# A change to a kernel

A Trainium2 kernel in raw Bass. Each change is traced through the code before it is run; then its result is given, and at the end why.

## The inputs

From the reference program:

~~~python
kernel_name = 'mk_xattn_ffn_d2_seqx_r8_7acc7f'
~~~

The reference program's inputs, by name, type and shape:

~~~text
x: float32 [8, 256, 128]
ctx_1024: float32 [8, 256, 128]
mask_Bx16xS2_ik1: int32 [8, 16, 256]
L0_xattn_Wq: float32 [128, 128]
L0_xattn_bq: float32 [128]
L0_xattn_Wk: float32 [128, 128]
L0_xattn_bk: float32 [128]
L0_xattn_Wv: float32 [128, 128]
L0_xattn_bv: float32 [128]
L0_ffn_W_router: float32 [128, 8]
L0_ffn_b_router: float32 [8]
L0_ffn_W1: float32 [8, 128, 512]
L0_ffn_b1: float32 [8, 512]
L0_ffn_W2: float32 [8, 512, 128]
L0_ffn_b2: float32 [8, 128]
L1_xattn_w_q: float32 [1024, 128]
L1_xattn_w_k: float32 [1024, 128]
L1_xattn_w_v: float32 [1024, 128]
L1_xattn_w_o: float32 [128, 1024]
L1_ffn_W_gate: float32 [128, 8]
L1_ffn_Wg: float32 [8, 128, 352]
L1_ffn_Wu: float32 [8, 128, 352]
L1_ffn_Wd: float32 [8, 352, 128]
~~~

## The kernel

This version passes the check below. Parts that the changes do not touch are left out, as marked.

~~~python
from contextlib import ExitStack
import numpy as np
import concourse.bass as bass
import concourse.mybir as mybir
from concourse.alu_op_type import AluOpType as ALU
F32, F32R, BF16 = mybir.dt.float32, mybir.dt.float32r, mybir.dt.bfloat16
I32, U32 = mybir.dt.int32, mybir.dt.uint32
ACT = mybir.ActivationFunctionType
AX = mybir.AxisListType.X
P = 128
B, S, D, H = 8, 256, 128, 16
QT = S // P
T = B * S
TT = T // P
# ... lines 15 to 17 left out
G = H // HB
M1 = H // 2
E, TOPK = 8, 2
F0, F1 = 512, 352
# ... lines 22 to 28 stand in the diff
NOWHERE = 5000
EPS = 1e-5
MASKED0 = float(2 ** 30)
MASKED1 = 1e30
# ... lines 33 to 37 left out
for _name, _w in (("ident", P), ("cq", 1), ("ck", 1), ("part1", 1), ("part2", 1), ("one8", E),
                  ("choice", E), ("region", E), ("lots", T // P), ("tile", NTILE), ("dest", TT * TOPK)):
# ... lines 40 to 76 left out
def program(nc, a, out):
    xs = [nc.dram_tensor(f"dispatch{n}", (ROWS, PAY), F32, kind="Internal").ap() for n in range(2)]
    yc = [nc.dram_tensor(f"results{n}", (TOPK * T, D), F32, kind="Internal").ap() for n in range(2)]
    with ExitStack() as ctx:
        def sb(name, shape, dt=F32):
            return ctx.enter_context(nc.sbuf_tensor(name, shape, dt))
        ps = ctx.enter_context(nc.psum_tensor("ps", [P, 8, 512], F32))
# ... lines 84 to 90 left out
        b1t = sb("b1t", [P, E, C0])
        stage = sb("stage", [P, 2, 1024])
        w_up = sb("w_up", [P, E * 2 * 2 * F1], F32R)
        w_dn = sb("w_dn", [P, E * C0 * D])
# ... lines 95 to 111 left out
        hot = sb("hot", [P, QT, TOPK, E], BF16)
# ... lines 113 to 116 left out
        dlt = sb("dlt", [P, TT])
        den = sb("den", [P, TT])
        hp = sb("hp", [P, QT, TOPK, E])
        sloti = sb("sloti", [P, 2, QT, TOPK], U32)
# ... lines 121 to 132 stand in the diff
        chib = sb("chib", [P, 2, S], F32R)
        ex = chib[:, :, :].rearrange("p r (l n) -> p r l n", l=2)
        dsti = sb("dsti", [P, 4], U32)
        mx1 = sb("mx1", [P, 2, 2, 3])
# ... lines 137 to 143 left out
        ident = cst("ident")
# ... lines 145 to 152 left out
        b2_bc = work[:, 12288:13312]
# ... lines 154 to 171 left out
        xt = work[:, 0:4 * PAY].rearrange("p (r n) -> p r n", r=4)
        he = work[:, 1024:2048].rearrange("p (r n) -> p r n", r=2)
        ht = work[:, 2048:3072].rearrange("p (r n) -> p r n", r=2)
        hb = work[:, 3072:4096].rearrange("p (r n) -> p r n", r=2)
        ye = work[:, 4096:4096 + 4 * D].rearrange("p (r n) -> p r n", r=4)
        sg = work[:, 5120:5120 + 2 * F1].rearrange("p (r n) -> p r n", r=2)
        yfin = work[:, 8192:12288].rearrange("p (c t d) -> p c t d", c=TOPK, t=TT)
        once = """consts_in bias_in xa_in xb_in wv_in wr_in wo_in b1_in b2_in mask_in
            st_in0 st_in1 wqk_in wqk_hi he_pad wqk_split wup_split st_split w2_in wd_in
            cb_ready mask_clear mask_ones mask_ready v0_clear v0_ready bias_chain bias_ready blank_set blank_ready slots_blank0 slots_blank1
            qk_chi v_evac a_psum a_max mt_psum qm_ready b_psum b_exp ot_psum o_rec o_mul mx_clear seen_set
            s_psum s_max s_nb s_exp s_rec s_norm pt_psum pt_evac v1_evac op_psum wl_hi wl_split up_in0 up_in1 up_hi up_lo fin_in0 fin_in1 fin_in2 fin_in3 fin_one fin_sum out_done
            passed_sp passed_ve passed_po ln0_stats rs0_ready ve_chain ve_root""".split()
        twice = dict(ctx_in0=64, ctx_in1=64, ctx_hi=B, ctx_split=B, ln_stats0=0, ln_stats1=4 * B, rs_chain0=0, rs_chain1=13 * (B - 1), rs_ready0=0, rs_ready1=B - 1, xn_ready=B, xt_psum=B, x_hi=B, x_split=B,
# ... lines 186 to 196 stand in the diff
        block = ctx.enter_context(nc.Block())
        def settle(eng):
            eng.sem_inc(s[{nc.sync: "passed_sp", nc.vector: "passed_ve"}.get(eng, "passed_po")], 1)
        def no(b):
            return 2 * b[0] + b[1]
        def par(b):
            return b[1] % 2
        def half(b):
            return b[0] + b[1] // 2
        def off(b, d):
            return (b[0], b[1] + d)
        def tno(t):
            return 4 * t[0] + t[1]
        def tq(t):
            return t[0] + t[1] // 4
        def pipeline(prologue, body, epilogue):
            prologue()
            for k in range(B):
                body((0, k), k < B - 1, k > 0)
            epilogue((0, B - 1))
        def pieces(b):
            q0 = {0: 0, 5: 4, 6: 8, 7: 12}.get(no(b)) if isinstance(b[0], int) else None
            return [] if q0 is None else list(range(q0, q0 + 4))
        def piece_parts(q):
            return stage[:, q % 2, 0:F1], w_up[:, 2 * q * F1:(2 * q + 1) * F1], w_up[:, (2 * q + 1) * F1:(2 * q + 2) * F1]
# ... lines 222 to 249 stand in the diff
            sp.dma_start(cf[:, :], a["cf"]).then_inc(s["consts_in"], 16)
            sp.dma_start(brow, a["brow"].to_broadcast([3, NB])).then_inc(s["bias_in"], 16)
            sp.dma_start(ct[:, 0, :], a["ctxT"][:, 0:S]).then_inc(s["ctx_in0"], 16)
# ... lines 253 to 255 left out
            sp.dma_start(x_sb[:, 4:TT, :], a["x"][4 * P:T, :].rearrange("(t p) d -> p t d", p=P)).then_inc(s["xb_in"], 16)
            sp.dma_start(wr[:, 0, :], a["wr0"]).then_inc(s["wr_in"], 16)
            sp.dma_start(wr[:, 1, :], a["wr1"]).then_inc(s["wr_in"], 16)
            sp.dma_start(b1t[:, :, :], a["b1t"]).then_inc(s["b1_in"], 16)
            sp.dma_start(b2_bc[:, :], a["b2"].to_broadcast([P, E * D])).then_inc(s["b2_in"], 16)
            sp.dma_start(wo1[:, :, :], a["wo1"]).then_inc(s["wo_in"], 16)
            sp.wait_ge(s["blank_ready"], 1)
            for l in range(2):
                sp.dma_start(xs[l][ROWS - P:ROWS, :], blank[:, :]).then_inc(s[f"slots_blank{l}"], 16)
            sp.dma_start(w_dn[:, :], a["w2"]).then_inc(s["w2_in"], 16)
# ... lines 266 to 269 left out
            for k in range(2, B):
                context(0, (0, k))
            def tiles(l):
                sp.wait_ge(*after(l, "ends_ready", 1))
                for e in range(E):
                    row = sp.value_load(ends_i[0:1, l, e:e + 1], min_val=e * REGION, max_val=e * REGION + T)
                    sp.dma_start(xs[l][bass.ds(row, P), :], blank[:, :]).then_inc(s[f"slots_blank{l}"], 16)
                sp.wait_ge(s[f"slots_blank{l}"], 16 * (1 + E))
# ... lines 278 to 300 stand in the diff
                results(0, (0, k))
                sp.dma_start(ct[:, k, :], a["ctxT"][:, k * S:(k + 1) * S]).then_inc(s[f"ctx_in{k}"], 16)
            sp.dma_start(w_dn[:, 0:E * C1 * D], a["wd"]).then_inc(s["wd_in"], 16)
            for k in range(2, B):
                sp.wait_ge(*after(0, "comb", k - 1))
# ... lines 306 to 309 left out
            for q in range(4):
                for ch in range(TOPK):
# ... lines 312 to 314 left out
        def _(pe):
            m = ps[:, 7, :]
            def transpose_x(l, c, free):
# ... lines 318 to 320 left out
                for t in range(QT):
                    tr = pe.transpose(m[:, t * P:(t + 1) * P], xn[:, par(c), t, :], ident)
                tr.then_inc(s["xt_psum"], 1)
            def project0(c, u):
# ... lines 325 to 336 left out
                for gi in range(2):
# ... lines 338 to 341 left out
                    mm = pe.matmul(o, sel[:, g * P:(g + 1) * P], maskb[:, no(c), :], start=False, stop=True)
                mm.then_inc(s["qk_psum"], 1)
            def values0(c):
                pe.wait_ge(*after(0, "qk_ready", 4 * no(c) + 3))
                for t in range(QT):
                    o = ps[:, 4, t * P:(t + 1) * P]
                    pe.matmul(o, ct[:, par(c), t * P:(t + 1) * P], wv0[:, :], start=True, stop=False)
                    mm = pe.matmul(o, cstb("ones"), cstb("bv"), start=False, stop=True)
                mm.then_inc(s["v_psum"], 1)
# ... lines 351 to 375 left out
            def transpose_max(c, gp):
                pe.wait_ge(s["a_max"], H * no(c) + 8 * gp + 8)
                for t in range(QT):
                    tr = pe.transpose(m[:, t * P:(t + 1) * P], mx0[:, gp, t, :], ident)
                tr.then_inc(s["mt_psum"], 1)
            def mix0(b, g):
# ... lines 382 to 388 left out
                for t in range(QT):
                    for j in range(HB):
                        h = HB * g + j
                        mm = pe.matmul(ps[32 * j:32 * j + 32, 6, (g % 2) * S:(g % 2 + 1) * S], v0[:, par(b), t, h, :],
# ... lines 393 to 395 left out
            def untranspose0(b):
                pe.wait_ge(*after(0, "pv_evac", 2 * no(b) + 2))
                for t in range(QT):
                    for g in range(G):
                        tr = pe.transpose(ps[:, 6 + t, g * P:(g + 1) * P], ot0[:, par(b), g, t * P:(t + 1) * P], ident)
                tr.then_inc(s["ot_psum"], 1)
            def transpose_t2(l, b, free):
# ... lines 403 to 405 left out
                for t in range(QT):
                    tr = pe.transpose(m[:, t * P:(t + 1) * P], pay[:, par(b), t, 0, 0:D], ident)
                tr.then_inc(s["t2_psum"], 1)
            def logits(l, b, free):
# ... lines 410 to 412 left out
                for t in range(QT):
                    o = m[:, t * E:(t + 1) * E]
                    mm = pe.matmul(o, xnt[:, t * P:(t + 1) * P], wr[:, l, :], start=True, stop=bool(l))
                    if l == 0:
                        mm = pe.matmul(o, cstb("ones"), cstb("br"), start=False, stop=True)
                mm.then_inc(s["lg_psum"], 1)
            def prefix(l, b, free):
# ... lines 420 to 430 left out
                mm = pe.matmul(m[:, E:QT * E], ones, hots[:, 0, :], start=False, stop=True, skip_group_check=True)
                if last:
                    o = m[:, QT * E:(QT + 1) * E]
                    pe.matmul(o, ones, seen[:, par(b), :], start=False, stop=False, skip_group_check=True)
                    for t in range(QT):
                        mm = pe.matmul(o, ones, hots[:, t, :], start=False, stop=(t == QT - 1), skip_group_check=True)
                mm.then_inc(s["pfx_psum"], 1)
            pe.wait_ge(s["consts_in"], 16)
            def body0(b):
                c, c2, d = off(b, 1), off(b, 2), off(b, -1)
                for n in range(H):
# ... lines 442 to 449 left out
                    if n == 2 and ahead(b, -1):
                        if ahead(b, 0):
                            pe.wait_ge(s["qm_ready"], 2 * no(b) + 2)
                        else:
                            pe.wait_ge(*after(0, "hp_done", no(d)))
# ... lines 455 to 488 left out
            batches(body0)
            def experts(l):
                pe.wait_ge(*after(l, "table_ready", 1))
# ... lines 492 to 537 stand in the diff
                if u == 0:
                    pe.wait_ge(*after(1, "x_split", no(c) + 1))
                if u == 4:
                    pe.wait_ge(*after(1, "ctx_split", no(c) + 1))
                for k in range(2):
                    for n, (i, j) in enumerate(((0, 0), (1, 0), (0, 1))):
                        mm = pe.matmul(ps[:, bank, k * S:(k + 1) * S], w1p[:, w, i, (mm_ + k) * P:(mm_ + k + 1) * P],
                                       hl[:, par(c), w, j, :], start=(n == 0), stop=(n == 2))
                mm.then_inc(s["qk_psum"], 1)
# ... lines 547 to 550 left out
            def values1(c, n, free, bank=7):
                t, hf = divmod(n, 2)
                pe.wait_ge(*free)
                for k, (i, j) in enumerate(((0, 0), (1, 0), (0, 1))):
                    mm = pe.matmul(ps[:, bank, :], hl[:, par(c), 1, i, t * P:(t + 1) * P], w1p[:, 2, j, hf * 512:(hf + 1) * 512],
                                   start=(k == 0), stop=(k == 2))
                mm.then_inc(s["v_psum"], 1)
# ... lines 558 to 575 left out
            def turn1(b, pp, first):
# ... lines 577 to 580 left out
                for e in range(2):
                    for k in range(3):
                        tr = pe.transpose(ps[:, 4 + e, k * P:(k + 1) * P], p1[:, pp % 2, e, k * P:(k + 1) * P], ident)
                tr.then_inc(s["pt_psum"], 1)
            def mix1(b, pp, first):
# ... lines 586 to 591 left out
                c0 = (pp % 2) * S
# ... lines 593 to 595 left out
                for e in range(2):
                    mm = pe.matmul(ps[64 * e:64 * e + 64, 6, c0 + P:c0 + S],
                                   v1[:, par(b), 1, (2 * pp + e) * DK1:(2 * pp + e + 1) * DK1],
                                   pt1[:, pp % 2, e, S:3 * P], start=False, stop=True, skip_group_check=True)
                mm.then_inc(s["pv_psum"], 1)
            def output1(b, free):
                pe.wait_ge(*free)
                pe.wait_ge(*after(1, "pv_evac", 4 * no(b) + 4))
                for t in range(QT):
                    for k in range(M1):
                        mm = pe.matmul(m[:, t * P:(t + 1) * P], ot1[:, k, t * P:(t + 1) * P], wo1[:, k, :],
# ... lines 607 to 680 left out
        def _(act):
# ... lines 682 to 684 left out
            def x_high(l, c):
                act.wait_ge(*after(l, "xt_psum", no(c) + 1))
                act.activation(hl[:, par(c), 0, 0, :], m[:, 0:S], ACT.Copy).then_inc(s["x_hi"], 1)
# ... lines 688 to 693 left out
            def values_out0(c):
# ... lines 695 to 697 left out
                act.activation(v0[:, par(c), :, :, 0:DK0], ps[:, 4, 0:S].rearrange("p (t h n) -> p t h n", t=QT, h=H),
                               ACT.Copy).then_inc(s["v_evac"], 1)
# ... lines 700 to 704 left out
            def take_out0(b, hf):
                act.wait_ge(*after(0, "pv_psum", 4 * no(b) + 2 * hf + 2))
                act.activation(ot0[:, par(b), 2 * hf:2 * hf + 2, :], ps[:, 6, :].rearrange("p (g n) -> p g n", g=2),
                               ACT.Copy).then_inc(s["pv_evac"], 1)
            def t2_out(l, b):
                act.wait_ge(*after(l, "t2_psum", no(b) + 1))
                act.activation(xnt[:, :], m[:, 0:S], ACT.Copy).then_inc(s["t2_evac"], 1)
# ... lines 712 to 715 left out
            act.activation(wqk[:, :, 0, :], stage[:, 0, :].rearrange("p (w n) -> p w n", w=2), ACT.Copy).then_inc(s["wqk_hi"], 1)
            act.wait_ge(s["mask_in"], 16)
            act.wait_ge(s["mask_clear"], 1)
            act.activation(maskb[0:H, :, :], maskraw, ACT.Copy).then_inc(s["mask_ready"], 1)
# ... lines 720 to 739 left out
            x_high(0, (0, 0))
            low_base((0, 0), 0)
            low_base((0, 0), 1)
# ... lines 743 to 766 stand in the diff
            experts(0)
            def qk_out(c, u, bank=7):
                act.wait_ge(*after(1, "qk_psum", 8 * no(c) + u + 1))
                dst = (kt1 if u // 4 else qt1)[:, par(c), 2 * (u % 4):2 * (u % 4) + 2, :]
                act.activation(dst, ps[:, bank, :].rearrange("p (k n) -> p k n", k=2), ACT.Copy).then_inc(s["qk_ready"], 1)
            def v_out(c, n, bank=7):
                t, hf = divmod(n, 2)
                act.wait_ge(*after(1, "v_psum", 4 * no(c) + n + 1))
                act.activation(v1[:, par(c), t, hf * 512:(hf + 1) * 512], ps[:, bank, :], ACT.Copy).then_inc(s["v1_evac"], 1)
            def load_piece(q):
                if q:
                    act.wait_ge(s["wl_split"] if q == 1 else s["up_lo"], 3 if q == 1 else q - 1)
                act.dma_start(stage[:, q % 2, 0:F1], a["wgu"][:, q * F1:(q + 1) * F1]).then_inc(s[f"up_in{q % 2}"], 16)
            act.wait_ge(s["wl_split"], 3)
            load_piece(0)
            def exps1(b, pp, first):
# ... lines 783 to 787 left out
                for e in range(2):
                    bk = ps[:, 2 * (pp % 2) + e, :]
                    for t, cols in ((0, slice(0, P)), (1, slice(P, 3 * P))):
                        ac = act.activation(p1[:, pp % 2, e, cols], bk[:, cols], ACT.Exp, scale=SC1,
                                            bias=nb1[:, pp % 2, e, t:t + 1], accum_out=rs1[:, pp % 2, e, t:t + 1])
                ac.then_inc(s["s_exp"], 1)
            def take_out1(b, k, first=False):
# ... lines 795 to 797 left out
                act.activation(ot1[:, 2 * k:2 * k + 2, :], ps[:, 6, :].rearrange("p (k n) -> p k n", k=2),
                               ACT.Copy).then_inc(s["pv_evac"], 1)
# ... lines 800 to 849 left out
        def _(ve):
# ... lines 851 to 938 left out
            def choose(l, b, parts=range(4)):
# ... lines 940 to 954 left out
                if 3 in parts:
                    ve.wait_ge(*after(l, "hot_done", n + 1))
                    need(ve, *after(l, "seen_done", 2 * n))
                    ve.tensor_tensor(hots[:, :, :], hot[:, :, 0, :], hot[:, :, 1, :], ALU.add).then_inc(s["hots_done"], 1)
            def weight_gap(l):
                ve.wait_ge(*after(l, "top_done", 2 * B))
                ve.tensor_tensor(dlt[:, :], top[:, :, 1], top[:, :, 0], ALU.subtract).then_inc(s["diff_done"], 1)
            def weigh(l):
                w = wts[:, l, :, :]
                ve.wait_ge(*after(l, "exp_done", 1))
                ve.tensor_scalar(den[:, :], edl[:, :], 1.0, None, ALU.add).then_inc(s["wts_den"], 1)
# ... lines 966 to 968 left out
                ve.tensor_tensor(w[:, :, 1], edl[:, :], w[:, :, 0], ALU.mult).then_inc(s["wts_done"], 1)
                ve.wait_ge(*after(l, "wts_done", 1))
            def place(l, b):
# ... lines 972 to 974 left out
                ve.tensor_tensor(hp[:, :, :, :], hot[:, :, :, :], pos[:, :, None, :].broadcast_to([P, QT, TOPK, E]),
                                 ALU.mult).then_inc(s["hp_done"], 1)
                ve.wait_ge(*after(l, "hp_done", n + 1))
                with nc.allow_low_precision(reason="slots are whole numbers"):
                    ve.tensor_reduce(sloti[:, par(b), :, :], hp[:, :, :, :], AX, ALU.add).then_inc(s["slot_ready"], 1)
            def table(l):
                k = 0
                def link(op):
                    nonlocal k
                    k += 1
                    op.then_inc(s["table"], 1)
                    ve.wait_ge(*after(l, "table", k))
                one = slice(0, 1)
                total = m[one, QT * E:(QT + 1) * E]
                ve.tensor_copy(ends_i[:, l, :], total).then_inc(s["ends_ready"], 1)
                link(ve.tensor_tensor(cnt[:, :], total, cst("region")[one, :], ALU.subtract))
                link(ve.tensor_tensor(lots[:, :, :], cnt[:, :, None].broadcast_to([1, E, T // P]),
                                      cst("lots")[one, None, :].broadcast_to([1, E, T // P]), ALU.is_gt))
                link(ve.tensor_reduce(ntl[:, :], lots[:, :, :], AX, ALU.add))
                link(ve.tensor_tensor_scan(ends[:, :], cst("one8")[one, :], ntl[:, :], 0.0, ALU.mult, ALU.add))
                link(ve.tensor_tensor(past[:, :, :], cst("tile")[one, :, None].broadcast_to([1, NTILE, E]),
                                      ends[:, None, :].broadcast_to([1, NTILE, E]), ALU.is_ge))
                link(ve.tensor_reduce(which[:, :], past[:, :, :], AX, ALU.add))
                link(ve.tensor_tensor(pastn[:, :, :], past[:, :, :], ntl[:, None, :].broadcast_to([1, NTILE, E]), ALU.mult))
                link(ve.tensor_reduce(before[:, :], pastn[:, :, :], AX, ALU.add))
                link(ve.tensor_tensor(before[:, :], cst("tile")[one, :], before[:, :], ALU.subtract))
                link(ve.tensor_scalar(before[:, :], before[:, :], float(P), None, ALU.mult))
                link(ve.scalar_tensor_tensor(out=before[:, :], in0=which[:, :], scalar=float(REGION), in1=before[:, :],
# ... lines 1003 to 1010 stand in the diff
                        link(ve.scalar_tensor_tensor(out=packf[:, :], in0=part, scalar=float(8 ** j), in1=packf[:, :],
                                                     op0=ALU.mult, op1=ALU.add))
                ve.tensor_copy(tile_e[:, l, :], packf[:, :]).then_inc(s["table_ready"], 1)
                ve.wait_ge(*after(l, "table_ready", 1))
            def split_bias(cols):
                x, h, o = brow[:, cols], browh[:, cols], brow_out[:, cols]
                link(ve.tensor_copy(h, x))
                link(ve.scalar_tensor_tensor(out=x, in0=h, scalar=cst("part1")[split3, :], in1=x, op0=ALU.mult, op1=ALU.add))
                link(ve.tensor_copy(h, x))
                ve.scalar_tensor_tensor(out=o, in0=h, scalar=cst("part2")[split3, :], in1=x, op0=ALU.mult,
                                        op1=ALU.add).then_inc(s["bias_ready"], 1)
# ... lines 1022 to 1062 left out
            ve.memset(whichp[:, :], 0.0).then_inc(s["mx_clear"], 1)
# ... lines 1064 to 1067 left out
            for part in range(2):
                for k in range(4):
                    stats0(k, part)
                ve.wait_ge(s["ln0_stats"], 4 * (part + 1))
# ... lines 1072 to 1077 left out
            ve.tensor_tensor(wqk[:, :, 1, :], stage[:, 0, :].rearrange("p (w n) -> p w n", w=2), wqk[:, :, 0, :],
                             ALU.subtract).then_inc(s["wqk_split"], 1)
# ... lines 1080 to 1096 left out
            batches(body0)
            def experts(l):
                if l == 0:
                    ve.wait_ge(s["b1_in"], 16)
# ... lines 1101 to 1141 stand in the diff
            experts(0)
            def combine(l, c):
                ve.wait_ge(*after(l, f"y_in{par(c)}", 32 * (half(c) + 1)))
                for ch in range(TOPK):
                    for t in range(QT):
                        w = wts[:, l, QT * no(c) + t, ch:ch + 1]
                        op = ve.scalar_tensor_tensor(out=tokens(c, t), in0=ybuf[:, par(c), ch, t, :], scalar=w,
                                                     in1=tokens(c, t), op0=ALU.mult, op1=ALU.add)
                    if ch == 0:
                        op.then_inc(s["comb_one"], 1)
                        ve.wait_ge(*after(l, "comb_one", no(c) + 1))
                op.then_inc(s["comb"], 1)
                ve.wait_ge(*after(l, "comb", no(c) + 1))
# ... lines 1155 to 1157 left out
            def row_max1(b, pp, first):
# ... lines 1159 to 1168 left out
                ve.tensor_scalar(nb1[:, r, :, :], mx1[:, r, :, 0:2], -SC1, None, ALU.mult).then_inc(s["s_nb"], 1)
# ... lines 1170 to 1182 left out
            def attend1(b):
                ve.wait_ge(s["op_psum"], no(b) + 1)
                for t in range(QT):
                    ve.tensor_tensor(tokens(b, t), tokens(b, t), m[:, t * P:(t + 1) * P], ALU.add).then_inc(s["x_add"], 1)
# ... lines 1187 to 1255 left out
        def _(po):
# ... lines 1257 to 1320 left out
            po.tensor_scalar(seen[:, 0, :], cst("region"), 1.0 / P, None, ALU.mult).then_inc(s["seen_set"], 1)
            context_split(0, (0, 1))
            norm_in0((0, 1))
            had = [0, 0]
# ... lines 1325 to 1327 left out
            def split_piece(src, n, q, more):
                if more:
                    load(q + 1, src, n)
                po.wait_ge(s[f"st_in{q % 2}"], 16 * had[q % 2])
# ... lines 1332 to 1335 left out
                po.tensor_tensor(lo, st, hi, ALU.subtract).then_inc(s["wup_split"], 1)
# ... lines 1337 to 1345 left out
            def send(l, b):
                po.wait_ge(*after(l, "pay_dest", 2 * no(b) + 2))
                po.wait_ge(*after(l, "pay_copy", no(b) + 1))
                po.wait_ge(*after(l, "slot_ready", no(b) + 1))
                for t in range(QT):
                    for ch in range(TOPK):
                        po.indirect_dma_start(xs[l], bass.IndirectOffsetOnAxis(ap=sloti[:, par(b), t, ch:ch + 1], axis=0),
                                              pay[:, par(b), t, ch, :], None, bounds_check=ROWS - 1,
                                              oob_is_err=False).then_inc(s[f"sent{par(b)}"], 16)
# ... lines 1355 to 1358 left out
            def body0(b):
# ... lines 1360 to 1375 left out
                if ahead(b, -1):
                    count_seen(0, off(b, -1))
                    send(0, off(b, -1))
                if no(b) == B - 1:
                    for w in range(2):
                        po.dma_start(stage[:, w, :], a["w1p"][:, w * 1024:(w + 1) * 1024]).then_inc(s[f"st_in{w}"], 16)
                        had[w] += 1
            po.wait_ge(s["slots_blank0"], 16)
# ... lines 1384 to 1409 stand in the diff
                n = 8 * no(b) + pp
                r = pp % 2
                po.wait_ge(s["s_rec"], n + 1)
                po.tensor_tensor(p1[:, r, :, 0:P], p1[:, r, :, 0:P], rc1[:, r, :, 0:1].broadcast_to([P, 2, P]), ALU.mult)
                po.tensor_tensor(p1[:, r, :, P:3 * P], p1[:, r, :, P:3 * P], rc1[:, r, :, 1:2].broadcast_to([P, 2, 2 * P]),
                                 ALU.mult).then_inc(s["s_norm"], 1)
            def body1(b, more, behind):
                for pp in range(M1):
                    norm1(b, pp)
                    if pp == 2 and more:
                        inverse_root(1, off(b, 2), 0)
# ... lines 1421 to 1434 left out
            po.tensor_scalar(seen[:, 0, :], cst("region"), 1.0 / P, None, ALU.mult).then_inc(s["seen_set"], 1)
# ... lines 1436 to 1490 left out
~~~

## The check

Each version is built for the chip and then run in the instruction-level simulator with its race detector on. The run must end, and the outputs must be finite and agree with the reference within bounds. A version can fail by a data race, a semaphore race, a deadlock, NaN or inf, wrong values, a read of memory that it has not written, or a refusal by the build. The simulator fills memory that was never written with NaN and refuses most reads of bytes that still belong to an earlier tile.

## Change 1, to the kernel above

~~~diff
--- before.py
+++ after.py
@@ -22,7 +22,8 @@
 C0 = F0 // P
 C1 = -(-F1 // P)
 FP1 = C1 * P
-NTILE = 40
+NTILE = 39
+WORDS = -(-NTILE // 4)
 REGION = T + P
 ROWS = E * REGION + P
 PAY = D + 1
@@ -121,12 +122,12 @@
         cnt = sb("cnt", [1, E])
         ntl = sb("ntl", [1, E])
         ends = sb("ends", [1, E])
-        whichp = sb("whichp", [1, NTILE + 8])
-        which = whichp[:, 3:3 + NTILE]
-        packf = sb("packf", [1, NTILE // 4 + 1])
+        whichp = sb("whichp", [1, 4 * WORDS])
+        which = whichp[:, 0:NTILE]
+        packf = sb("packf", [1, WORDS])
         before = sb("before", [1, NTILE])
         ends_i = sb("ends_i", [1, 2, E], I32)
-        tile_e = sb("tile_e", [1, 2, NTILE // 4 + 1], I32)
+        tile_e = sb("tile_e", [1, 2, WORDS], I32)
         tile_row = sb("tile_row", [1, 2, NTILE], I32)
         rec0 = sb("rec0", [P, QT, H])
         att0 = sb("att0", [P, QT, H, DK0])
@@ -186,11 +187,11 @@
                      qk_psum=4 * B, qk_ready=4 * B, v_psum=B, pv_psum=4 * B, pv_evac=2 * B, x_add=B,
                      pay_ready=B, pay_dest=2 * B, pay_copy=B, t2_psum=B, t2_evac=B, lg_psum=B, top_done=2 * B, idx_done=2 * B,
                      hot_done=B, hots_done=B, seen_done=2 * (B - 1), diff_done=1, exp_done=1, wts_den=1, wts_one=1, wts_done=1, pfx_psum=B,
-                     hp_done=B, slot_ready=B, sent0=256, sent1=256, table=19, table_ready=1, ends_ready=1,
+                     hp_done=B, slot_ready=B, sent0=256, sent1=256, table=17, table_ready=1, ends_ready=1,
                      e_x=NTILE, e_xhi=NTILE, e_xlo=NTILE, e_h=NTILE, e_hs=0, e_hcopy=NTILE, e_ht=NTILE,
-                     e_htev=NTILE, e_y=NTILE, e_yev=NTILE, e_dst=NTILE, comb_one=B, comb=B, y_in0=128, y_in1=128)
+                     e_htev=2 * NTILE, e_y=NTILE, e_yev=NTILE, e_dst=NTILE, comb_one=B, comb=B, y_in0=128, y_in1=128)
         for k in range(4):
-            twice.update({f"xe_in{k}": 4 * NTILE, f"es_out{k}": 4 * NTILE})
+            twice.update({f"xe_in{k}": 16 * len(range(k, NTILE, 4)), f"es_out{k}": 16 * len(range(k, NTILE, 4))})
         s = {n: ctx.enter_context(nc.semaphore(n)) for n in [*once, *twice]}
         def after(l, name, count):
             return s[name], count + l * twice[name]
@@ -222,28 +223,15 @@
         def ahead(b, d):
             return not isinstance(b[0], int) or 0 <= no(b) + d < B
         def need(eng, sem, count):
-            if not (isinstance(count, int) and count <= 0):
+            if count > 0:
                 eng.wait_ge(sem, count)
         def batches(body):
             for k in range(-1, B + 1):
                 body((0, k))
-        def steps(eng, step, begin=lambda i: None):
-            table = begin(0)
-            for k in range(4):
-                step((0, k), k, table)
-            with eng.Fori(1, NTILE // 4) as i:
-                table = begin(i)
-                for k in range(4):
-                    step((i, k), 4, table)
-            table = begin(NTILE // 4)
-            for k in range(3):
-                step((0, NTILE + k), NTILE + k, table)
-        def experts_of(eng, l, i):
-            return eng.value_load(tile_e[0:1, l, bass.ds(i, 1)], min_val=0, max_val=8 ** 6 - 1)
-        def expert(table, t, d):
-            return (table >> (3 * (t[1] % 4 - d + 3))) & 7
-        def live(known, d):
-            return known - d >= 0 and (known < NTILE or known - d < NTILE)
+        def word_of(eng, l, t):
+            return eng.value_load(tile_e[0:1, l, t // 4:t // 4 + 1], min_val=0, max_val=8 ** 4 - 1)
+        def expert(word, t):
+            return (word >> (3 * (t % 4))) & 7
         @block.sync
         def _(sp):
             sp.dma_start(x_sb[:, 0:4, :], a["x"][0:4 * P, :].rearrange("(t p) d -> p t d", p=P)).then_inc(s["xa_in"], 16)
@@ -278,23 +266,20 @@
                 sp.wait_ge(*after(l, "table_ready", 1))
                 sp.wait_ge(*after(l, "sent0", 16 * QT * TOPK * B // 2))
                 sp.wait_ge(*after(l, "sent1", 16 * QT * TOPK * B // 2))
-                for k in range(4):
-                    row = sp.value_load(tile_row[0:1, l, k:k + 1], min_val=0, max_val=ROWS - P)
+                for t in range(NTILE):
+                    k = t % 4
+                    if t >= 4:
+                        sp.wait_ge(*after(l, "e_x", t - 3))
+                        sp.wait_ge(*after(l, "e_dst", t - 3))
+                    row = sp.value_load(tile_row[0:1, l, t:t + 1], min_val=0, max_val=ROWS - P)
                     sp.dma_start(xt[:, k, :], xs[l][bass.ds(row, P), :]).then_inc(s[f"xe_in{k}"], 16)
-                with sp.Fori(1, NTILE // 4) as i:
-                    for k in range(4):
-                        sp.wait_ge(*after(l, "e_x", 4 * i + k - 3))
-                        sp.wait_ge(*after(l, "e_dst", 4 * i + k - 3))
-                        settle(sp)
-                        row = sp.value_load(tile_row[0:1, l, bass.ds(4 * i + k, 1)], min_val=0, max_val=ROWS - P)
-                        sp.dma_start(xt[:, k, :], xs[l][bass.ds(row, P), :]).then_inc(s[f"xe_in{k}"], 16)
             def results(l, c):
                 for ch in range(TOPK):
                     src = yc[l][ch * T + no(c) * S:ch * T + (no(c) + 1) * S, :].rearrange("(t p) d -> p t d", p=P)
                     sp.dma_start(ybuf[:, par(c), ch, :, :], src).then_inc(s[f"y_in{par(c)}"], 16)
             def all_out(l):
                 for k in range(4):
-                    sp.wait_ge(*after(l, f"es_out{k}", 16 * (NTILE // 4)))
+                    sp.wait_ge(*after(l, f"es_out{k}", 16 * len(range(k, NTILE, 4))))
             tiles(0)
             all_out(0)
             for k in range(2):
@@ -492,46 +477,48 @@
                 pe.wait_ge(s["up_lo" if l else "wup_split"], 2 * E if l else E)
                 pe.wait_ge(s["wd_in" if l else "w2_in"], 16)
                 pe.wait_ge(*after(l, "hp_done", B))
-                if l == 1:
+                if l:
                     pe.wait_ge(s["he_pad"], 1)
                 cc, ff = (C1, F1) if l else (C0, F0)
-                def step(t, known, table):
-                    e_up = expert(table, t, 1) if live(known, 1) else None
-                    e_dn = expert(table, t, 3) if live(known, 3) else None
-                    if live(known, 0):
-                        pe.wait_ge(*after(l, f"xe_in{t[1] % 4}", 16 * (tq(t) + 1)))
-                        if known:
-                            pe.wait_ge(*after(l, "e_xlo", tno(t)))
-                        pe.transpose(ps[:, 0, 0:P], xt[:, t[1] % 4, 0:D], ident).then_inc(s["e_x"], 1)
-                    if live(known, 1):
-                        u = off(t, -1)
-                        pe.wait_ge(*after(l, "e_xlo", tno(u) + 1))
-                        if known > 2:
-                            pe.wait_ge(*after(l, "e_hcopy", tno(u) - 1))
+                e = []
+                for t in range(NTILE + 3):
+                    if t < NTILE:
+                        if t % 4 == 0:
+                            word = word_of(pe, l, t)
+                        e.append(expert(word, t))
+                        pe.wait_ge(*after(l, f"xe_in{t % 4}", 16 * (t // 4 + 1)))
+                        if t:
+                            pe.wait_ge(*after(l, "e_xlo", t))
+                        pe.transpose(ps[:, 0, 0:P], xt[:, t % 4, 0:D], ident).then_inc(s["e_x"], 1)
+                    u = t - 1
+                    if 0 <= u < NTILE:
+                        pe.wait_ge(*after(l, "e_xlo", u + 1))
+                        if u >= 2:
+                            pe.wait_ge(*after(l, "e_hcopy", u - 1))
                         for half_ in range(2 if l else 1):
-                            bk = 1 + 2 * par(u) + half_ if l else 1 + par(u)
+                            bank = 1 + 2 * (u % 2) + half_ if l else 1 + u % 2
                             for n, (i, j) in enumerate(((0, 0), (1, 0), (0, 1))):
-                                w = w_up[:, bass.ds(e_up * (ff * (4 if l else 2)) + (2 * half_ + j) * ff, ff)]
-                                mm = pe.matmul(ps[:, bk, 0:ff], ex[:, par(u), i, :], w, start=(n == 0), stop=(n == 2))
+                                w = w_up[:, bass.ds(e[u] * (ff * (4 if l else 2)) + (2 * half_ + j) * ff, ff)]
+                                mm = pe.matmul(ps[:, bank, 0:ff], ex[:, u % 2, i, :], w, start=(n == 0), stop=(n == 2))
                         mm.then_inc(s["e_h"], 1)
-                    if live(known, 2):
-                        u = off(t, -2)
-                        pe.wait_ge(*after(l, "e_hcopy", tno(u) + 1))
-                        if known > 3:
-                            pe.wait_ge(*after(l, "e_htev", tno(u) - 1))
+                    u = t - 2
+                    if 0 <= u < NTILE:
+                        pe.wait_ge(*after(l, "e_hcopy", u + 1))
+                        if u >= 2:
+                            pe.wait_ge(*after(l, "e_htev", (u - 1) * (1 if l else 2)))
                         for k in range(cc):
-                            tr = pe.transpose(ps[:, 5 + par(u), k * P:(k + 1) * P], he[:, par(u), k * P:(k + 1) * P], ident)
+                            bank, c0 = (3 + 2 * (k // 2) + u % 2, (k % 2) * P) if l == 0 else (5 + u % 2, k * P)
+                            tr = pe.transpose(ps[:, bank, c0:c0 + P], he[:, u % 2, k * P:(k + 1) * P], ident)
                         tr.then_inc(s["e_ht"], 1)
-                    if live(known, 3):
-                        u = off(t, -3)
-                        pe.wait_ge(*after(l, "e_htev", tno(u) + 1))
-                        if known > 3:
-                            pe.wait_ge(*after(l, "e_yev", tno(u)))
+                    u = t - 3
+                    if u >= 0:
+                        pe.wait_ge(*after(l, "e_htev", (u + 1) * (1 if l else 2)))
+                        if u:
+                            pe.wait_ge(*after(l, "e_yev", u))
                         for k in range(cc):
-                            mm = pe.matmul(ps[:, 7, 0:D], ht[:, par(u), k * P:(k + 1) * P],
-                                           w_dn[:, bass.ds(e_dn * (cc * D) + k * D, D)], start=(k == 0), stop=(k == cc - 1))
+                            mm = pe.matmul(ps[:, 7, 0:D], ht[:, u % 2, k * P:(k + 1) * P],
+                                           w_dn[:, bass.ds(e[u] * (cc * D) + k * D, D)], start=(k == 0), stop=(k == cc - 1))
                         mm.then_inc(s["e_y"], 1)
-                steps(pe, step, lambda i: experts_of(pe, l, i))
             experts(0)
             def project1(c, u, bank=7):
                 w, mm_ = u // 4, 2 * (u % 4)
@@ -743,24 +730,40 @@
             batches(body0)
             weight_exp(0)
             def experts(l):
-                def step(t, known, table):
-                    if live(known, 0):
-                        act.wait_ge(*after(l, "e_x", tno(t) + 1))
-                        if known > 1:
-                            act.wait_ge(*after(l, "e_h", tno(t) - 1))
-                        act.activation(ex[:, par(t), 0, :], ps[:, 0, 0:P], ACT.Copy).then_inc(s["e_xhi"], 1)
-                    if live(known, 1):
-                        u = off(t, -1)
-                        act.wait_ge(*after(l, "e_h", tno(u) + 1))
+                if l == 0:
+                    act.wait_ge(s["b1_in"], 16)
+                    act.wait_ge(*after(l, "table_ready", 1))
+                e = []
+                for t in range(NTILE + 3):
+                    if t < NTILE:
                         if l == 0:
-                            if known > 2:
-                                act.wait_ge(*after(l, "e_ht", tno(u) - 1))
-                            act.activation(he[:, par(u), :], ps[:, 1 + par(u), :], ACT.Copy).then_inc(s["e_hcopy"], 1)
+                            if t % 4 == 0:
+                                word = word_of(act, l, t)
+                            e.append(expert(word, t))
+                        act.wait_ge(*after(l, "e_x", t + 1))
+                        if t >= 2:
+                            act.wait_ge(*after(l, "e_h", t - 1))
+                        act.activation(ex[:, t % 2, 0, :], ps[:, 0, 0:P], ACT.Copy).then_inc(s["e_xhi"], 1)
+                    u = t - 1
+                    if 0 <= u < NTILE:
+                        act.wait_ge(*after(l, "e_h", u + 1))
+                        if l == 0:
+                            if u >= 2:
+                                act.wait_ge(*after(l, "e_ht", u - 1))
+                            act.activation(he[:, u % 2, :], ps[:, 1 + u % 2, :], ACT.Copy).then_inc(s["e_hcopy"], 1)
                         else:
-                            if known > 2:
-                                act.wait_ge(*after(l, "e_hcopy", tno(u) - 1))
-                            act.activation(sg[:, par(u), :], ps[:, 1 + 2 * par(u), 0:F1], ACT.Silu).then_inc(s["e_hs"], 1)
-                steps(act, step)
+                            if u >= 2:
+                                act.wait_ge(*after(l, "e_hcopy", u - 1))
+                            act.activation(sg[:, u % 2, :], ps[:, 1 + 2 * (u % 2), 0:F1], ACT.Silu).then_inc(s["e_hs"], 1)
+                    u = t - 2
+                    if l == 0 and 0 <= u < NTILE:
+                        act.wait_ge(*after(l, "e_ht", u + 1))
+                        if u >= 2:
+                            act.wait_ge(*after(l, "e_y", u - 1))
+                        for k in range(2):
+                            ac = act.activation(ht[:, u % 2, (2 + k) * P:(3 + k) * P], ps[:, 5 + u % 2, k * P:(k + 1) * P], ACT.Relu,
+                                                bias=b1t[:, bass.ds(e[u], 1), 2 + k])
+                        ac.then_inc(s["e_htev"], 1)
             for w in range(3):
                 act.wait_ge(s[f"st_in{w % 2}"], 16 * (E // 2 + 1 + w // 2))
                 act.activation(w1p[:, w, 0, :], stage[:, w % 2, :], ACT.Copy).then_inc(s["wl_hi"], 1)
@@ -1003,8 +1006,8 @@
                                              op0=ALU.mult, op1=ALU.add))
                 link(ve.tensor_scalar(tile_row[:, l, :], before[:, :], float(E * REGION), None, ALU.min))
                 link(ve.tensor_scalar(which[:, :], which[:, :], float(E - 1), None, ALU.min))
-                for j in range(6):
-                    part = whichp[:, j:j + 4 * (NTILE // 4) + 1:4]
+                for j in range(4):
+                    part = whichp[:, j:j + 4 * WORDS - 3:4]
                     if j == 0:
                         link(ve.tensor_copy(packf[:, :], part))
                     else:
@@ -1101,41 +1104,45 @@
                     ve.wait_ge(s["b2_in"], 16)
                 else:
                     ve.memset(he[:, :, F1:FP1], 0.0).then_inc(s["he_pad"], 1)
-                def step(t, known, table):
-                    e2 = expert(table, t, 2) if l == 0 and live(known, 2) else None
-                    e3 = expert(table, t, 3) if l == 0 and live(known, 3) else None
-                    if live(known, 0):
-                        ve.wait_ge(*after(l, "e_xhi", tno(t) + 1))
-                        ve.tensor_tensor(ex[:, par(t), 1, :], ps[:, 0, 0:P], ex[:, par(t), 0, :], ALU.subtract).then_inc(s["e_xlo"], 1)
-                    if l == 1 and live(known, 1):
-                        u = off(t, -1)
-                        ve.wait_ge(*after(l, "e_hs", tno(u) + 1))
-                        if known > 2:
-                            ve.wait_ge(*after(l, "e_ht", tno(u) - 1))
-                        ve.tensor_tensor(he[:, par(u), 0:F1], sg[:, par(u), :], ps[:, 2 + 2 * par(u), 0:F1], ALU.mult).then_inc(s["e_hcopy"], 1)
-                    if live(known, 2):
-                        u = off(t, -2)
-                        ve.wait_ge(*after(l, "e_ht", tno(u) + 1))
-                        if known > 3:
-                            ve.wait_ge(*after(l, "e_y", tno(u) - 1))
+                e = []
+                for t in range(NTILE + 3):
+                    if t < NTILE:
                         if l == 0:
-                            for k in range(C0):
-                                b1 = b1t[:, bass.ds(e2, 1), k]
-                                op = ve.tensor_scalar(ht[:, par(u), k * P:(k + 1) * P], ps[:, 5 + par(u), k * P:(k + 1) * P],
-                                                      b1, 0.0, ALU.add, ALU.max)
-                            op.then_inc(s["e_htev"], 1)
+                            if t % 4 == 0:
+                                word = word_of(ve, l, t)
+                            e.append(expert(word, t))
+                        ve.wait_ge(*after(l, "e_xhi", t + 1))
+                        ve.tensor_tensor(ex[:, t % 2, 1, :], ps[:, 0, 0:P], ex[:, t % 2, 0, :],
+                                         ALU.subtract).then_inc(s["e_xlo"], 1)
+                    u = t - 1
+                    if l and 0 <= u < NTILE:
+                        ve.wait_ge(*after(l, "e_hs", u + 1))
+                        if u >= 2:
+                            ve.wait_ge(*after(l, "e_ht", u - 1))
+                        ve.tensor_tensor(he[:, u % 2, 0:F1], sg[:, u % 2, :], ps[:, 2 + 2 * (u % 2), 0:F1],
+                                         ALU.mult).then_inc(s["e_hcopy"], 1)
+                    u = t - 2
+                    if 0 <= u < NTILE:
+                        ve.wait_ge(*after(l, "e_ht", u + 1))
+                        if u >= 2:
+                            ve.wait_ge(*after(l, "e_y", u - 1))
+                        if l == 0:
+                            for k in range(2):
+                                op = ve.tensor_scalar(ht[:, u % 2, k * P:(k + 1) * P], ps[:, 3 + u % 2, k * P:(k + 1) * P],
+                                                      b1t[:, bass.ds(e[u], 1), k], 0.0, ALU.add, ALU.max)
                         else:
-                            ve.tensor_copy(ht[:, par(u), 0:FP1], ps[:, 5 + par(u), 0:FP1]).then_inc(s["e_htev"], 1)
-                    if live(known, 3):
-                        u = off(t, -3)
-                        ve.wait_ge(*after(l, "e_y", tno(u) + 1))
-                        if not (known < 4 or (isinstance(u[0], int) and tno(u) < 4)):
-                            ve.wait_ge(*after(l, f"es_out{u[1] % 4}", 16 * tq(u)))
+                            op = ve.tensor_copy(ht[:, u % 2, 0:FP1], ps[:, 5 + u % 2, 0:FP1])
+                        op.then_inc(s["e_htev"], 1)
+                    u = t - 3
+                    if u >= 0:
+                        ve.wait_ge(*after(l, "e_y", u + 1))
+                        if u >= 4:
+                            ve.wait_ge(*after(l, f"es_out{u % 4}", 16 * (u // 4)))
                         if l == 0:
-                            ve.tensor_tensor(ye[:, u[1] % 4, :], ps[:, 7, 0:D], b2_bc[:, bass.ds(e3 * D, D)], ALU.add).then_inc(s["e_yev"], 1)
+                            ve.tensor_tensor(ye[:, u % 4, :], ps[:, 7, 0:D], b2_bc[:, bass.ds(e[u] * D, D)],
+                                             ALU.add).then_inc(s["e_yev"], 1)
                         else:
-                            ve.tensor_copy(ye[:, u[1] % 4, :], ps[:, 7, 0:D]).then_inc(s["e_yev"], 1)
-                steps(ve, step, (lambda i: None) if l else (lambda i: experts_of(ve, l, i)))
+                            ve.tensor_copy(ye[:, u % 4, :], ps[:, 7, 0:D]).then_inc(s["e_yev"], 1)
             for w in range(3):
                 ve.wait_ge(s["wl_hi"], w + 1)
                 ve.tensor_tensor(w1p[:, w, 1, :], stage[:, w % 2, :], w1p[:, w, 0, :], ALU.subtract).then_inc(s["wl_split"], 1)
@@ -1384,26 +1391,21 @@
             batches(body0)
             po.wait_ge(s["wl_split"], 1)
             po.dma_start(stage[:, 0, :], a["w1p"][:, 2048:3072]).then_inc(s["st_in0"], 16)
-            had[0] += 1
             def experts(l):
-                def scatter(u):
-                    po.wait_ge(*after(l, "e_dst", tno(u) + 1))
-                    po.wait_ge(*after(l, "e_yev", tno(u) + 1))
-                    settle(po)
-                    k = u[1] % 4
-                    po.indirect_dma_start(yc[l], bass.IndirectOffsetOnAxis(ap=dsti[:, k:k + 1], axis=0), ye[:, k, :], None,
-                                          bounds_check=TOPK * T - 1, oob_is_err=False).then_inc(s[f"es_out{k}"], 16)
-                def step(t, known, table):
-                    if live(known, 3):
-                        scatter(off(t, -3))
-                    if live(known, 0):
-                        k = t[1] % 4
-                        po.wait_ge(*after(l, f"xe_in{k}", 16 * (tq(t) + 1)))
-                        if not (known < 4):
-                            po.wait_ge(*after(l, f"es_out{k}", 16 * tq(t)))
-                            settle(po)
+                for t in range(NTILE + 3):
+                    u = t - 3
+                    if u >= 0:
+                        k = u % 4
+                        po.wait_ge(*after(l, "e_dst", u + 1))
+                        po.wait_ge(*after(l, "e_yev", u + 1))
+                        po.indirect_dma_start(yc[l], bass.IndirectOffsetOnAxis(ap=dsti[:, k:k + 1], axis=0), ye[:, k, :], None,
+                                              bounds_check=TOPK * T - 1, oob_is_err=False).then_inc(s[f"es_out{k}"], 16)
+                    if t < NTILE:
+                        k = t % 4
+                        po.wait_ge(*after(l, f"xe_in{k}", 16 * (t // 4 + 1)))
+                        if t >= 4:
+                            po.wait_ge(*after(l, f"es_out{k}", 16 * (t // 4)))
                         po.tensor_copy(dsti[:, k:k + 1], xt[:, k, D:PAY].bitcast(U32)).then_inc(s["e_dst"], 1)
-                steps(po, step)
             experts(0)
             context_split(1, (0, 0))
             def norm1(b, pp):
~~~

### Trace

1. Hunks in order.
- NTILE goes from 40 to 39, and WORDS = 10 is new.
- `whichp` becomes [1, 40], `packf` and `tile_e` 10 wide; `which` starts at column 0.
- `table` per layer goes 19 to 17, `e_htev` becomes 2*NTILE, and the `xe_in`/`es_out` bases are counted per slot.
- `need` tests only `count > 0`; `steps`, `experts_of` and `live` go; `word_of` and `expert(word, t)` come.
- SP `tiles` is unrolled, and the `all_out` totals change.
- PE experts are unrolled; at l == 0 the hidden transposes use banks 3, 4, 5, 6.
- ACT experts are unrolled; ACT gains the Relu of columns 2 and 3 of `ht`, with an increment of `e_htev`.
- Table packing takes four digits.
- VE experts are unrolled and keep k = 0, 1 at l == 0.
- Pool experts are unrolled, and `had[0] += 1` is removed.

2. Are 39 tiles enough? There are 2048*2 = 4096 payload rows in 8 experts. The sum of the ceilings is at most floor((4096 + 8*127)/128) = floor(39.9) = 39, so the new count covers the worst routing.

3. Packing. `whichp[:, j:j + 4 * WORDS - 3:4]` is j : j+37 : 4, columns j through j+36, ten elements. For j = 3 it ends at column 39, which `which` (0:39) never writes. That column is written by `ve.memset(whichp[:, :], 0.0)`, earlier on the same engine. The word holds digit j at 8**j, at most 4095, exact in fp32. `(word >> (3 * (t % 4))) & 7` gives tile t, and the last word, 9, serves t = 36, 37, 38. Nothing is wrong in the decode.

4. `table=17`. Links are cnt, lots, ntl, ends, past, which, pastn, before, subtraction, multiplication by P, the REGION step, tile_row and clamp: 13. The four digits make 17. The base agrees.

5. Slot counts. `len(range(k, 39, 4))` is 10, 10, 10, 9, so the totals are 160, 160, 160, 144. At t = 38, k = 2, Pool waits `xe_in2` >= 16*10, the tenth load. At u = 38 VE waits `es_out2` >= 144, the scatter of tile 34. SP refills slot k at t = 4 after `e_x` >= 1 and `e_dst` >= 1, and at t = 38 after >= 35, tile 34's readers. `all_out` matches the bases. These close.

6. `had[0]` and `settle`. ACT waits for the third `w1p` piece with its own `16 * (E // 2 + 1 + w // 2)`. `had` is used by `split_piece`; no printed call follows the removed line. The removed settle calls stood with the runtime loop or its scatters, while the data waits beside them remain.

7. Buses of PSUM in layer 0. x transpose bank 0, up projection banks 1 + u % 2, hidden 3 + u % 2 for k = 0, 1 and 5 + u % 2 for k = 2, 3, down projection 7. VE reads 3/4 and ACT reads 5/6, so the two readers never share a bank. Columns c0 = 0 or 128 fit one 2 KiB bank. Some of the earlier attention users of banks 3 and 4 are in left-out lines.

8. New ACT operands. `b1t[:, bass.ds(e[u], 1), 2 + k]` is a [P, 1] bias; ACT now waits `b1_in` 16 and `table_ready` before it. Input is PSUM and output SBUF fp32, which ScalarE may do. ACT writes `ht` columns 256:512 and VE 0:256, disjoint. Each waits `e_y` >= u-1 before reusing the slot, so tile u-2 has been consumed.

9. Now the shared semaphore. ACT: `ac.then_inc(s["e_htev"], 1)`; VE: `op.then_inc(s["e_htev"], 1)`. PE: `pe.wait_ge(*after(l, "e_htev", (u + 1) * (1 if l else 2)))` before the down projection. For u = 0 the threshold is 2. The intended pair is ACT tile 0 and VE tile 0. Could ACT tile 0 and ACT tile 1 supply it?

10. Run it. PE at t = 2 issues the hidden transposes of tile 0, `e_ht` = 1. At t = 3 PE waits `e_xlo` >= 3, which VE gave at its own t = 2, before its `ht` work for tile 0. PE then does the up projection of tile 2 and, for u = 1, waits `e_hcopy` >= 2; for u = 1 there is no `e_htev` wait (`u >= 2` is false). It issues the transposes of tile 1, `e_ht` = 2. Only after that, still in t = 3, does it reach the wait for `e_htev` >= 2.

11. ACT in that window: at t = 2 it did xhi(2), hcopy(1), and Relu of tile 0 once `e_ht` >= 1, giving `e_htev` = 1. At t = 3 its waits are `e_x` >= 4, `e_h` >= 2, `e_h` >= 3, `e_ht` >= 1 (for u = 2), then `e_ht` >= 2 for tile 1; the `e_y` test needs u >= 2 and is absent. PE has supplied all of these by step 10. ACT's tile 1 increment makes `e_htev` = 2. None of these waits needs VE's tile 0 `ht` write: VE is last known past xlo(2).

12. Does another wait hold ACT back for later tiles? Threshold 2(u+1) can be met by ACT 0..u+1 plus VE 0..u-1, a sum of (u+2)+u = 2u+2. ACT for tile u+1 waits `e_y` >= u, the down projection of tile u-1, issued by PE at t = u+2. That needs `e_htev` >= 2u, with the same ambiguity, and `e_yev` >= u-1, VE's result of tile u-2. VE's `ht` work for tile u is not implied. At u = 20: ACT's tile 21 needs `e_y` >= 20, and the wait for 42 can be met by 22 from ACT and 20 from VE. The window stays open for all but the last tile, where ACT has no tile 39 to run ahead with.

13. What follows if it opens: PE's down projection reads `ht` columns 0:256 of tile u before or while VE writes them, a data race too. The hidden-transposes wait `(u - 1) * 2` has the same weakness for banks 3/4. Engines run unsynchronised except through semaphores, per the Trainium skill's architecture page, so typical timing is no order. In layer 1 only VE increments `e_htev`, after base 78, and the threshold is unambiguous there.

14. Weighing: decode, counts, slots and banks close where printed. The fault is one counter fed by two engines, with a wait that a later increment of one can meet in place of the missing increment of the other. It is present on every run from the first down projection of layer 0. The data race on `ht` is its consequence and needs the bad order. The forecast is that the check reports a semaphore race on `e_htev` first.

Verdict before the run: it fails with a semaphore race (chance of passing: 7 in 100).

### Result

The version failed with a semaphore race.

~~~text
SemaphoreRace: Activation (I-11216) increments semaphore 226:e_htev from 2 to 3 and is not ordered after PE (I-19468)'s wait for it >= 2, which can be met by DVE (I-14161) (incremented it to 2) and also by this update: on hardware the wait may pass after either.
~~~

## Trying a fix

Steps 9 to 12 found it. Activation I-11216 is ACT's tile 1 Relu, DVE I-14161 is VE's tile 0 half, and PE I-19468 is the down projection's wait for 2. Each producer needs its own counter; `e_hs`, with base 0, stands free in layer 0.

~~~diff
--- before.py
+++ after.py
@@ -189,6 +189,6 @@
                      hot_done=B, hots_done=B, seen_done=2 * (B - 1), diff_done=1, exp_done=1, wts_den=1, wts_one=1, wts_done=1, pfx_psum=B,
                      hp_done=B, slot_ready=B, sent0=256, sent1=256, table=17, table_ready=1, ends_ready=1,
-                     e_x=NTILE, e_xhi=NTILE, e_xlo=NTILE, e_h=NTILE, e_hs=0, e_hcopy=NTILE, e_ht=NTILE,
-                     e_htev=2 * NTILE, e_y=NTILE, e_yev=NTILE, e_dst=NTILE, comb_one=B, comb=B, y_in0=128, y_in1=128)
+                     e_x=NTILE, e_xhi=NTILE, e_xlo=NTILE, e_h=NTILE, e_hs=NTILE, e_hcopy=NTILE, e_ht=NTILE,
+                     e_htev=NTILE, e_y=NTILE, e_yev=NTILE, e_dst=NTILE, comb_one=B, comb=B, y_in0=128, y_in1=128)
         for k in range(4):
             twice.update({f"xe_in{k}": 16 * len(range(k, NTILE, 4)), f"es_out{k}": 16 * len(range(k, NTILE, 4))})
@@ -506,5 +506,7 @@
                         pe.wait_ge(*after(l, "e_hcopy", u + 1))
                         if u >= 2:
-                            pe.wait_ge(*after(l, "e_htev", (u - 1) * (1 if l else 2)))
+                            pe.wait_ge(*after(l, "e_htev", u - 1))
+                            if l == 0:
+                                pe.wait_ge(*after(l, "e_hs", u - 1))
                         for k in range(cc):
                             bank, c0 = (3 + 2 * (k // 2) + u % 2, (k % 2) * P) if l == 0 else (5 + u % 2, k * P)
@@ -513,5 +515,7 @@
                     u = t - 3
                     if u >= 0:
-                        pe.wait_ge(*after(l, "e_htev", (u + 1) * (1 if l else 2)))
+                        pe.wait_ge(*after(l, "e_htev", u + 1))
+                        if l == 0:
+                            pe.wait_ge(*after(l, "e_hs", u + 1))
                         if u:
                             pe.wait_ge(*after(l, "e_yev", u))
@@ -764,5 +768,5 @@
                             ac = act.activation(ht[:, u % 2, (2 + k) * P:(3 + k) * P], ps[:, 5 + u % 2, k * P:(k + 1) * P], ACT.Relu,
                                                 bias=b1t[:, bass.ds(e[u], 1), 2 + k])
-                        ac.then_inc(s["e_htev"], 1)
+                        ac.then_inc(s["e_hs"], 1)
             for w in range(3):
                 act.wait_ge(s[f"st_in{w % 2}"], 16 * (E // 2 + 1 + w // 2))
~~~

PE now waits for tile u's half from VE on `e_htev` and from ACT on `e_hs`, so neither engine's later tile can stand in for the other. Both counters end layer 0 at 39, which the new bases give, and no semaphore is added. The waits form no new cycle. What remains is a fault hidden by the first, likely in left-out users of banks 3 and 4 or in the removed `settle` calls. Chance of passing: 80 in 100.

The patched version passed the check.

The pass confirms that one counter per producer closes the fault; the patched version was not run on a chip. Two PE waits of layer 0 have the threshold 2: the down projection's for tile 0 and the hidden transposes' for tile 2. The message does not tell them apart, so naming the first rests on program order; the patch splits the counter at both. The patch cures it, orders nothing beyond each tile's two halves, and gives up no printed overlap. Layer 0's VE half could have taken `e_hs` instead. The forecast's doubts about left-out users of banks 3 and 4 and the `settle` calls were guesses; no fault from them appeared.

## Why change 1 failed

Behind the simulator's message stands this rule: an increment that a wait did not count, but by which the wait can also be met, must be ordered after the wait, or after the increments it counted. Before the change only VE fed `e_htev`, in program order.

A chip could be harmed: for u = 0 `if u:` skips the `e_yev` wait, so PE could read `ht` columns 0:256 before VE writes them. Bad data on a chip: not run.

The trace in hindsight. The forecast was right; steps 9 to 11 decided it. Step 13 is false in "reads `ht` columns 0:256 of tile u before or while VE writes them": this holds only for u = 0. For u >= 1 PE next waits `e_yev` >= u, and VE issues result u-1 after its `ht` work for tile u. It is also false in "has the same weakness for banks 3/4": the summed count is as weak, but the data are ordered. For u = 2 PE first waits `e_xlo` >= 4, and VE's xlo(3) follows its read of tile 0; later tiles have the `e_yev` wait before them.

The trace missed the other direction. At u = 36 and 37 no later xhi holds VE back, so VE's half of tile u+1 can stand in for ACT's Relu of tile u. For u = 36 the threshold 74 can be met by 38 from VE and 36 from ACT, so PE can read columns 256:512 before ACT writes tile 36's values there.

The patched version's separate counters end both cases. Steps 6 and 7 leaned partly on left-out lines; its pass settles those doubts for the simulator.

To carry over. When work that fed one counter is split over two engines, check for each summed threshold, in both directions and at the last tiles too, whether one engine's next increment can replace the other's missing one. Then check which other waits, earlier or later, still order the data.
